# A change to a kernel

A Trainium2 kernel in raw Bass. Each change is traced through the code before it is run; then its result is given, and at the end why.

## The inputs

From the reference program:

~~~python
kernel_name = 'mk_early_fusion_d4_tok_img768_r4_2c52f2'
~~~

The reference program's inputs, by name, type and shape:

~~~text
x: float32 [16, 3, 84, 84]
txt: float32 [16, 77, 192]
L0_tok_conv_w: float32 [192, 3, 16, 16]
L0_tok_conv_b: float32 [192]
L0_tok_pos_table: float32 [1024, 192]
L0_attn_W_qkv: float32 [576, 192]
L0_attn_b_qkv: float32 [576]
L0_ffn_ln1_g: float32 [192]
L0_ffn_ln1_b: float32 [192]
L0_ffn_qkv_w: float32 [192, 576]
L0_ffn_qkv_b: float32 [576]
L0_ffn_proj_w: float32 [192, 192]
L0_ffn_proj_b: float32 [192]
L0_ffn_ln2_g: float32 [192]
L0_ffn_ln2_b: float32 [192]
L0_ffn_gate_w: float32 [192, 8]
L0_ffn_w1: float32 [8, 192, 768]
L0_ffn_b1: float32 [8, 768]
L0_ffn_w2: float32 [8, 768, 192]
L0_ffn_b2: float32 [8, 192]
L1_attn_qkv_w: float32 [576, 192]
L1_attn_qkv_b: float32 [576]
L1_attn_ln_g: float32 [192]
L1_attn_ln_b: float32 [192]
L1_ffn_ln_gamma: float32 [192]
L1_ffn_ln_beta: float32 [192]
L1_ffn_router_w: float32 [192, 8]
L1_ffn_w1: float32 [8, 192, 768]
L1_ffn_w2: float32 [8, 768, 192]
L2_attn_W_q_lin: float32 [192, 192]
L2_attn_b_q_lin: float32 [192]
L2_attn_W_k_lin: float32 [192, 192]
L2_attn_b_k_lin: float32 [192]
L2_attn_W_v_lin: float32 [192, 192]
L2_attn_b_v_lin: float32 [192]
L2_attn_W_q_loc: float32 [192, 192]
L2_attn_b_q_loc: float32 [192]
L2_attn_W_k_loc: float32 [192, 192]
L2_attn_b_k_loc: float32 [192]
L2_attn_W_v_loc: float32 [192, 192]
L2_attn_b_v_loc: float32 [192]
L2_attn_W_out: float32 [192, 192]
L2_attn_b_out: float32 [192]
L2_attn_W_g1: float32 [576, 192]
L2_attn_b_g1: float32 [192]
L2_attn_W_g2: float32 [192, 192]
L2_attn_b_g2: float32 [192]
L2_attn_gamma1: float32 [192]
L2_attn_beta1: float32 [192]
L2_ffn_P: float32 [8, 192, 16]
L2_ffn_C: float32 [8, 64, 16]
L2_ffn_W1: float32 [8, 64, 16, 32]
L2_ffn_b1: float32 [8, 64, 32]
L2_ffn_W2: float32 [8, 64, 32, 16]
L2_ffn_b2: float32 [8, 64, 16]
L2_ffn_G1: float32 [128, 64]
L2_ffn_g1b: float32 [64]
L2_ffn_G2: float32 [64, 192]
L2_ffn_g2b: float32 [192]
L3_attn_w_attn: float32 [192, 576]
L3_attn_w_proj: float32 [192, 192]
L3_attn_b_proj: float32 [192]
L3_ffn_gate_weight: float32 [16, 192]
L3_ffn_Wg: float32 [16, 768, 192]
L3_ffn_Wu: float32 [16, 768, 192]
L3_ffn_Wd: float32 [16, 192, 768]
L3_ffn_Ws_g: float32 [384, 192]
L3_ffn_Ws_u: float32 [384, 192]
L3_ffn_Ws_d: float32 [192, 384]
~~~

## The kernel

This version passes the check below. Parts that the changes do not touch are left out, as marked.

~~~python
from contextlib import ExitStack
import concourse.bass as bass
from concourse import mybir
B = 16
L = 102
NP = 25
D = 192
C = 2
K = D // C
H = 12
HD = D // H
RG = 4
HT = H // RG
HP = 32
T = B * L
CONV_K = 6
GB = 4
G = B // GB
NG = GB * L
PADS = 6
EPS = 1e-5
E01 = 8
F = 768
FM = F // 128
NS = 8
NR = 16
NM = 64
KEEP = 4
MT = NM // 4
PAIRS = ((1, 1), (1, 2), (2, 1), (2, 2), (1, 3), (3, 1), (2, 3), (3, 2))
HALF = B // 2
E3 = 16
CAP = T * 2 // E3
ROUNDS = -(-CAP // 8)
# ... lines 35 to 39 left out
TILES = (2 * T + E01 * 127) // 128
# ... lines 41 to 45 left out
AX = mybir.AxisListType
# ... lines 47 to 72 left out
    at, where = 0, {}
# ... lines 74 to 80 left out
    def at(self, name, groups=1):
        rows, start, cols = self.where[name]
        view = self.tile[0:rows, start:start + cols]
        return view if groups == 1 else view.rearrange("p (a n) -> p a n", a=groups)
class Steps:
    def __init__(self, eng, sem, before=0):
        self.eng, self.sem, self.before, self.n = eng, sem, before, 0
    def done(self, ins):
        ins.then_inc(self.sem, 1)
        self.n += 1
    def wait(self):
        self.eng.wait_ge(self.sem, self.before + self.n)
SEM_BANK = 72
def fill(pe, g, bank, n):
    halves = g["pack_const"][:, 0:256].bitcast(BF16)
    for _ in range(n):
        pe.matmul(bank, halves[:, 0:128], halves[:, :], start=True, stop=True)
# ... lines 98 to 109 left out
    def sb(self, name, shape, dt=F32):
        return self.stack.enter_context(self.nc.sbuf_tensor(f"{self.phase}_{name}", shape, dt))
# ... lines 112 to 127 left out
        ps = g["ps"]
# ... lines 129 to 167 left out
        self.stats = m.sb(name + "_stats", [L, 2, 6])
        self.moments = m.sb(name + "_moments", [L, 2, 2])
        self.shifted = m.sb(name + "_shifted", [L, 2])
        self.rstd = m.sb(name + "_rstd", [L, 2])
        self.pause = m.sb(name + "_pause", [1, 1])
        self.neg_half = g["const"].at("neg_half")
        self.var_ready, self.rstd_ready = m.sem(name + "_var_ready"), m.sem(name + "_rstd_ready")
# ... lines 175 to 190 left out
def retention(nc, g):
# ... lines 192 to 194 left out
    ps, h = g["ps"], g["h"]
    with ExitStack() as stack:
        m = Memory(nc, g, stack, "ret")
        stats = m.sb("stats", [L, GB, 6])
        moments = m.sb("moments", [L, 2, GB, 2])
        shifted = m.sb("shifted", [L, GB])
        rstd = m.sb("rstd", [L, GB])
        z = m.sb("z", [L, 2, GB, D])
        xT = m.sb("xT", [K, 2, C, GB, L])
# ... lines 204 to 208 left out
        var_ready, rstd_ready, z_ready = m.sem("var_ready"), m.sem("rstd_ready"), m.sem("z_ready")
        xT_ps, xT_ready, qk_ps, qk_ready = m.sem("xT_ps"), m.sem("xT_ready"), m.sem("qk_ps"), m.sem("qk_ready")
# ... lines 211 to 280 left out
        def _(act):
            def turned(q, a):
                act.wait_ge(xT_ps, 2 * q + a + 1)
                act.activation(xT[:, q % 2, :, 2 * a:2 * a + 2, :].rearrange("p c b n -> p c (b n)"),
                               pair_bank(0, K)[:, 0:C * 2 * L].rearrange("p (c n) -> p c n", c=C), ACT.Copy)\
                   .then_inc(xT_ready, 1)
# ... lines 287 to 303 left out
        def _(pool):
            for q in range(G):
                pool.wait_ge(var_ready, q + 1)
                pool.tensor_tensor(rstd[:, :], shifted[:, :], g["const"].at("neg_half16")[:, 0:GB], ALU.pow)\
                    .then_inc(rstd_ready, 1)
        @block.vector
        def _(dve):
            steps = Batch(dve, dve_steps)
            def normalise(q):
# ... lines 313 to 318 left out
                dve.tensor_scalar(shifted[:, :], moments[:, q % 2, :, 1], EPS, None, ALU.add).then_inc(var_ready, 1)
                dve.wait_ge(rstd_ready, q + 1)
                for b in range(GB):
                    dve.tensor_scalar(z[:, q % 2, b, :], h[:, GB * q + b, :], moments[:, q % 2, b, 0:1],
                                      rstd[:, b:b + 1], ALU.subtract, ALU.mult).then_inc(z_ready, 1)
            def add_up(q, a):
                dve.wait_ge(o_ps, 2 * q + a + 1)
                there = h[:, GB * q + 2 * a:GB * q + 2 * a + 2, :].rearrange("p b d -> p (b d)")
                dve.tensor_tensor(there, there, pair_bank(3, L)[:, 0:2 * D], ALU.add).then_inc(added, 1)
            def values_kept(q, a):
                dve.wait_ge(v_ps, 2 * q + a + 1)
                dve.tensor_tensor(v[:, 2 * a:2 * a + 2, :], pair_bank(1, L)[:, 0:2 * D].rearrange("p (b d) -> p b d", b=2),
                                  w.at("bv").unsqueeze(1).broadcast_to([L, 2, D]), ALU.add).then_inc(v_ready, 1)
            def decayed(q):
                dve.wait_ge(s_ps, q + 1)
                dve.tensor_tensor(sT[:, :, :], pair_bank(2, L)[:, 0:NG].rearrange("p (b n) -> p b n", b=GB),
                                  w.at("decay").unsqueeze(1).broadcast_to([L, GB, L]), ALU.mult).then_inc(s_ready, 1)
# ... lines 336 to 347 left out
def softmax_attention(nc, g, phase, residual, mask=None, conv=False, project=True, dram=None, experts=None,
# ... lines 349 to 352 left out
    ps, h, x = g["ps"], g["h"], g.get("x")
    two_norms = residual != "plain"
# ... lines 355 to 359 left out
    with ExitStack() as stack:
# ... lines 361 to 364 left out
        xT = m.sb("xT", [K, 2, C, L])
# ... lines 366 to 387 left out
        z_ready, xT_ps, xT_ready = m.sem("z_ready"), m.sem("xT_ps"), m.sem("xT_ready")
# ... lines 389 to 420 left out
        def _(pe):
            def transposes(n, j):
                pe.wait_ge(z_ready, 2 * n + j + 1)
# ... lines 424 to 427 left out
            def queries_and_keys(n, j):
                pe.wait_ge(xT_ready, 2 * n + j + 1)
# ... lines 430 to 445 left out
            def out_products(i, j):
                pe.wait_ge(oT_ready, 2 * i + j + 1)
                for c in range(C):
                    last = pe.matmul(y_at(j), oT[:, j, c, :], w.at("wo", C)[:, c, :],
                                     start=(c == 0), stop=(c == C - 1))
                last.then_inc(y_ps, 1)
# ... lines 452 to 516 left out
        def _(act):
            def xT_copies(n, j):
# ... lines 519 to 529 left out
                last.then_inc(xT_ready, 1)
# ... lines 531 to 600 left out
        def _(pool):
# ... lines 602 to 618 left out
            if keep:
                pool.wait_ge(raw_loaded, 16)
                for n in range(3):
# ... lines 622 to 624 left out
                    if n < 2:
                        pool.wait_ge(parts_ready, 2 * n + 1)
                        pool.tensor_tensor(raw, raw, parts[n], ALU.subtract).then_inc(parts_ready, 1)
# ... lines 628 to 639 left out
        def _(dve):
# ... lines 641 to 670 left out
            def end_last(n):
                for ins in (norm2 if two_norms else norm).apply(
                        dve, n, [(x if two_norms else h)[:, tile, :] for tile in pair(n)],
                        [z[:, j:j + 1, :] for j in range(2)]):
                    ins.then_inc(z_ready, 1)
# ... lines 676 to 720 left out
            def divide(i, j, steps):
# ... lines 722 to 727 left out
                dve.tensor_tensor(into.rearrange("p (r t n) -> p t r n", r=RG, t=HT), heads[:, :, :, 0:HD],
                                  sums.unsqueeze(3).broadcast_to([L, HT, RG, HD]), ALU.mult).then_inc(o_ready, 1)
            def add_up(i, j, steps):
                tile = ds(2 * i + j, 1)
                if project:
                    dve.wait_ge(y_ps, 2 * i + j + 1)
                    dve.tensor_tensor(y[:, j, :], y_at(j), w.at("bo"), ALU.add).then_inc(y_taken, 1)
                    dve.wait_ge(y_taken, freed + 2 * i + j + 1)
                    add = y[:, j:j + 1, :]
                else:
                    dve.wait_ge(o_ready, o_before + 2 * i + j + 1)
                    add = o[:, j:j + 1, :]
                if residual == "normed":
                    dve.tensor_tensor(x[:, tile, :], x[:, tile, :], add, ALU.add)
                else:
                    dve.tensor_tensor(h[:, tile, :], h[:, tile, :], add, ALU.add)
# ... lines 744 to 786 left out
def gated_fusion(nc, g):
    w = g["l2a"]
    ident = g["const"].at("ident")
    ps, h, x, xT, o = g["ps"], g["h"], g["x"], g["xT_all"], g["o_all"]
    with ExitStack() as stack:
# ... lines 792 to 801 left out
        gate = m.sb("gate", [L, GB, D])
# ... lines 803 to 813 left out
        fused_ready, fT_ps, fT_ready, y_ps, y_added = (
            m.sem("fused_ready"), m.sem("fT_ps"), m.sem("fT_ready"), m.sem("y_ps"), m.sem("y_added"))
# ... lines 816 to 824 left out
        def four(q):
            return slice(q * GB, (q + 1) * GB)
        @block.tensor
        def _(pe):
# ... lines 829 to 858 left out
            def mix_transposes(q):
                pe.wait_ge(lin_o_ready, q + 1)
                if q:
                    pe.wait_ge(y_added, q)
                for n in range(2):
                    for c in range(C):
                        for b in range(GB):
                            src = lin_o[:, q % 2, b, :] if n == 0 else o[:, q * GB + b, :]
                            last = pe.transpose(ps[0:K, 0, n * C + c, b * L:(b + 1) * L], src[:, c * K:(c + 1) * K],
                                                ident[0:L, 0:L])
                        last.then_inc(mixT_ps, 1)
# ... lines 870 to 877 left out
            def gate_products(q):
                pe.wait_ge(hid_ready, 2 * (q + 1))
                for b in range(GB):
                    for c in range(C):
                        last = pe.matmul(rows_at(0, 2, b), hidT[:, c, b * L:(b + 1) * L], w.at("wg2", C)[:, c, :],
                                         start=(c == 0), stop=(c == C - 1))
                last.then_inc(gate_ps, 1)
            def fused_transposes(q):
                pe.wait_ge(fused_ready, q + 1)
                for c in range(C):
                    for b in range(GB):
                        last = pe.transpose(ps[0:K, 0, c, b * L:(b + 1) * L], fused[:, b, c * K:(c + 1) * K],
                                            ident[0:L, 0:L])
                    last.then_inc(fT_ps, 1)
            def out_products(q):
                pe.wait_ge(fT_ready, 2 * (q + 1))
                for b in range(GB):
                    for c in range(C):
# ... lines 896 to 919 stand in the diff
                for n, bias in enumerate(("lin_bq", "lin_bk")):
                    for c in range(C):
                        act.wait_ge(lin_ps, 4 * q + n * C + c + 1)
# ... lines 923 to 935 left out
            def mix_copies(q):
                for n in range(2 * C):
                    act.wait_ge(mixT_ps, 4 * q + n + 1)
                    act.activation(mixT[:, n, :], ps[0:K, 0, n, 0:NG], ACT.Copy).then_inc(mixT_ready, 1)
# ... lines 940 to 944 left out
            def gate_sigmoids(q):
                act.wait_ge(gate_in, q + 1)
                act.activation(gate[:, :, :], gate[:, :, :], ACT.Sigmoid).then_inc(gate_open, 1)
            def fused_copies(q):
# ... lines 949 to 968 stand in the diff
        @block.vector
        def _(dve):
            steps = Batch(dve, dve_steps)
# ... lines 972 to 988 left out
            def lin_results(q):
                dve.wait_ge(lin_o_ps, q + 1)
                for n in range(2):
                    last = dve.tensor_scalar(lin_d[:, 2 * n:2 * n + 2].unsqueeze(2), pair_at(1, 0, n, D + 1)[:, :, D:D + 1],
# ... lines 993 to 998 left out
                    dve.wait_ge(mixT_ps, 4 * (q - 1))
                for n in range(2):
                    last = dve.tensor_tensor(lin_o[:, q % 2, 2 * n:2 * n + 2, :], pair_at(1, 0, n),
                                             lin_d[:, 2 * n:2 * n + 2].unsqueeze(2).broadcast_to([L, 2, D]), ALU.mult)
                last.then_inc(lin_o_ready, 1)
            def differences(q):
                steps.done(dve.tensor_tensor(diff[:, :, :], lin_o[:, q % 2, :, :], o[:, four(q), :], ALU.subtract))
            def gates(q):
                dve.wait_ge(gate_ps, q + 1)
                for n in range(2):
                    last = dve.tensor_tensor(gate[:, 2 * n:2 * n + 2, :], pair_at(0, 2, n),
                                             w.at("bg2").unsqueeze(1).broadcast_to([L, 2, D]), ALU.add)
                last.then_inc(gate_in, 1)
            def fuse(q):
                dve.wait_ge(gate_open, q + 1)
                steps.wait()
                steps.done(dve.tensor_tensor(diff[:, :, :], diff[:, :, :], gate[:, :, :], ALU.mult))
# ... lines 1016 to 1018 left out
                dve.tensor_tensor(fused[:, :, :], diff[:, :, :], o[:, four(q), :], ALU.add).then_inc(fused_ready, 1)
            def base(q):
                steps.done(dve.tensor_tensor(h[:, four(q), :], h[:, four(q), :], x[:, four(q), :], ALU.add))
                steps.wait()
                steps.done(dve.tensor_tensor(h[:, four(q), :], h[:, four(q), :],
                                             w.at("bo").unsqueeze(1).broadcast_to([L, GB, D]), ALU.add))
            def add_up(q):
                dve.wait_ge(y_ps, q + 1)
                steps.wait()
                for n in range(2):
                    pair = slice(q * GB + 2 * n, q * GB + 2 * n + 2)
# ... lines 1030 to 1051 stand in the diff
        g["o_all"] = stack.enter_context(nc.sbuf_tensor("o_all", [L, B, D], F32))
        softmax_attention(nc, g, "l2a", "keep", mask="band", project=False, dram=dram, experts="l1")
        gated_fusion(nc, g)
class Batch:
    def __init__(self, eng, sem):
        self.eng, self.sem, self.n = eng, sem, 0
    def done(self, ins):
        ins.then_inc(self.sem, 1)
        self.n += 1
    def wait(self):
        self.eng.wait_ge(self.sem, self.n)
def routed_experts(nc, g, dram, phase, pack, func, two_norms):
    w, const = g[pack], g["const"]
    ident, iota = const.at("ident"), const.at("iota")
    bias = "b2" in g["down_fields"][phase]
    ps, h, x = g["ps"], g["h"], g["x"]
    xs, ys = g["xs"], g["ys"]
    width = g["down_width"][phase]
    NE = B * E01
# ... lines 1071 to 1081 stand in the diff
        best = m.sb("best", [L, B, 8])
        place = m.sb("place", [L, B, 8], U32)
        placef = m.sb("placef", [L, B, 2])
# ... lines 1085 to 1088 left out
        picked = m.sb("picked", [L, B, 2, E01])
        both = m.sb("both", [L, B, E01])
        before = [m.sb(f"before{n}", [L, 8 + B, E01]) for n in range(2)]
        held = m.sb("held", [L, E01])
        enough = m.sb("enough", [L, E01, 13])
        tiles_of = [m.sb(f"tiles_of{n}", [L, 4 + E01]) for n in range(2)]
# ... lines 1095 to 1103 left out
        passed = m.sb("passed", [1, TILES, E01])
        ownerf = m.sb("ownerf", [1, TILES])
        owner = m.sb("owner", [1, TILES], mybir.dt.int32)
# ... lines 1107 to 1117 left out
        var_ready, rstd_ready = m.sem("var_ready"), m.sem("rstd_ready")
        z_ready, xT_ps, xT_ready = m.sem("z_ready"), m.sem("xT_ps"), m.sem("xT_ready")
        logits_ps, gap_ready, ratio_ready = m.sem("logits_ps"), m.sem("gap_ready"), m.sem("ratio_ready")
        both_ready, count_ps, slot_ready = m.sem("both_ready"), m.sem("count_ps"), m.sem("slot_ready")
        owner_ready = m.sem("owner_ready")
# ... lines 1123 to 1126 left out
        x_before = 16 * (TILES // 3) * earlier
# ... lines 1128 to 1132 left out
        block = stack.enter_context(nc.Block())
        def down_at(expert, name):
            start, cols = g["down_fields"][phase][name]
# ... lines 1136 to 1143 stand in the diff
            return ps[:, 0, 2 * (i % 2) + half, 0:3 * 128]
        def y_bank(i):
            return ps[:, 1, 2 + i % 2, 0:D]
        @block.sync
        def _(sp):
# ... lines 1149 to 1159 left out
            sp.wait_ge(z_ready, B)
            sp.dma_start(xs.rearrange("(b t) d -> t b d", b=B), z[:, 0:B, :]).then_inc(z_stored, 16)
            sp.wait_ge(owner_ready, 1)
            for i in range(3):
                load_up(i)
            for i in range(TILES):
                if i + 3 < TILES:
                    load_up(i + 3)
                if i:
                    store(i - 1)
            store(TILES - 1)
            for j in range(2):
# ... lines 1172 to 1180 stand in the diff
                if i >= 3:
                    pool.wait_ge(xtT_ps, i - 2)
                pool.indirect_dma_start(xt[:, i % 3, :], None, xs,
# ... lines 1184 to 1186 left out
        def _(pe):
# ... lines 1188 to 1207 left out
            def down_products(i, expert):
# ... lines 1209 to 1211 left out
                wd = down_at(expert, "w")
                for t in range(FM):
                    last = pe.matmul(y_bank(i), hidden[:, i % 2, t, :], wd[:, t * D:(t + 1) * D],
# ... lines 1215 to 1221 stand in the diff
                    pe.wait_ge(z_ready, q * GB + b + 1)
                    for c in range(C):
# ... lines 1224 to 1241 stand in the diff
            pe.matmul(ps[0:L, 1, 1, NE:2 * NE], const.at("earlier"), flat, start=True, stop=True)\
              .then_inc(count_ps, 1)
            pe.wait_ge(named_ready, 1)
            for n in range(2 * B):
                if n % 8 == 0:
                    pe.wait_ge(at_row_ready, n // 8 + 1)
                last = pe.matmul(ps[:, 1, 2, 0:2 * TILES], at_row[:, n, :],
# ... lines 1249 to 1252 left out
            pe.wait_ge(owner_ready, 1)
            pe.wait_ge(down_loaded, 16 * E01)
# ... lines 1255 to 1263 left out
        def _(act):
            for q in range(G):
# ... lines 1266 to 1269 left out
                last.then_inc(xT_ready, 1)
            act.wait_ge(gap_ready, 1)
            act.activation(ratio[:, :], gap[:, :], ACT.Exp).then_inc(ratio_ready, 1)
            if bias:
                act.wait_ge(owner_ready, 1)
                act.wait_ge(down_loaded, 16 * E01)
# ... lines 1276 to 1288 left out
                        last = act.activation(hidden[:, i % 2, 3 * half:3 * half + 3, :].rearrange("p t n -> p (t n)"),
                                              hid_bank(i, half), func)
                    last.then_inc(hid_ready, 1)
# ... lines 1292 to 1330 stand in the diff
            steps.done(dve.tensor_tensor(picked[:, :, :, :].rearrange("p b k e -> p (b k) e"),
                                         iota[:, 0:E01].unsqueeze(1).broadcast_to([L, 2 * B, E01]),
                                         placef[:, :, :].rearrange("p b k -> p (b k)").unsqueeze(2)
                                         .broadcast_to([L, 2 * B, E01]), ALU.is_equal))
# ... lines 1335 to 1353 left out
            steps.done(dve.tensor_tensor(enough[:, :, :], held[:, :].unsqueeze(2).broadcast_to([L, E01, 13]),
                                         iota[:, 0:13].unsqueeze(1).broadcast_to([L, E01, 13]), ALU.is_gt))
            steps.wait()
            steps.done(dve.tensor_reduce(tiles_of[0][:, 4:4 + E01], enough[:, :, :], AX.X, ALU.add))
            for n, far in enumerate((1, 2, 4)):
                steps.wait()
                steps.done(dve.tensor_tensor(tiles_of[(n + 1) % 2][:, 4:4 + E01], tiles_of[n % 2][:, 4:4 + E01],
                                             tiles_of[n % 2][:, 4 - far:4 + E01 - far], ALU.add))
            steps.wait()
            steps.done(dve.scalar_tensor_tensor(rank[:, :, :],
# ... lines 1364 to 1378 stand in the diff
            steps.wait()
            steps.done(dve.tensor_reduce(slotf[:, :, :].rearrange("p b k -> p (b k)"),
                                         where[:, :, :, :].rearrange("p b k e -> p (b k) e"), AX.X, ALU.add))
# ... lines 1382 to 1389 left out
            steps.done(dve.tensor_tensor(at_tile[:, :, :], iota[:, 0:TILES].unsqueeze(1).broadcast_to([L, 2 * B, TILES]),
                                         splitf[:, 0, :].unsqueeze(2).broadcast_to([L, 2 * B, TILES]), ALU.is_equal))
            steps.wait()
            dve.tensor_tensor(named[:, :, 0, :], at_tile[:, :, :],
                              const.at("sample").unsqueeze(2).broadcast_to([L, 2 * B, TILES]), ALU.mult)
            dve.tensor_scalar(named[:, :, 1, :], at_tile[:, :, :], const.at("token"), None, ALU.mult)\
               .then_inc(named_ready, 1)
            for n in range(0, 2 * B, 8):
# ... lines 1398 to 1403 stand in the diff
            dve.scalar_tensor_tensor(tokens[:, :], token_sums[:, 0:TILES], float(L), token_sums[:, TILES:2 * TILES],
                                     ALU.mult, ALU.add).then_inc(tokens_ready, 1)
            def rows_turned(i):
# ... lines 1407 to 1409 left out
                for c in range(C):
                    last = dve.tensor_scalar(xtT[:, i % 2, c, :], turned(i)[:, c * 128:(c + 1) * 128],
                                             w.at("g")[:, c:c + 1], w.at("b")[:, c:c + 1], ALU.mult, ALU.add)
# ... lines 1413 to 1425 left out
            if bias:
                dve.wait_ge(owner_ready, 1)
                dve.wait_ge(down_loaded, 16 * E01)
# ... lines 1429 to 1434 left out
def sub_gates(nc, g, dram, sub, base):
    w = g["l2f"]
    ident = g["const"].at("ident")
    ps, h = g["ps"], g["h"]
# ... lines 1439 to 1441 left out
    with ExitStack() as stack:
        m = Memory(nc, g, stack, f"l2g{base}")
        stats = m.sb("stats", [L, HALF, 6])
        moments = m.sb("moments", [L, HALF, 2])
        shifted = m.sb("shifted", [L, HALF])
        rstd = m.sb("rstd", [L, HALF])
        z = m.sb("z", [L, GB, D])
        xT = m.sb("xT", [K, 2, C * L])
# ... lines 1450 to 1453 left out
        best = m.sb("best", [L, NS, 8])
        kept = m.sb("kept", [L, HALF, NS, 8])
# ... lines 1456 to 1461 left out
        gate = m.sb("gate", [L, 2, NS, NM])
# ... lines 1463 to 1466 left out
        var_ready, rstd_ready, z_ready = m.sem("var_ready"), m.sem("rstd_ready"), m.sem("z_ready")
        xT_ps, xT_ready, sT_ps, sT_ready = m.sem("xT_ps"), m.sem("xT_ready"), m.sem("sT_ps"), m.sem("sT_ready")
# ... lines 1469 to 1522 left out
        def _(pool):
            pool.wait_ge(var_ready, 1)
            pool.tensor_tensor(rstd[:, :], shifted[:, :], g["const"].at("neg_half16")[:, 0:HALF], ALU.pow)\
                .then_inc(rstd_ready, 1)
        @block.tensor
        def _(pe):
            def turn_rows(n):
                pe.wait_ge(z_ready, n + 1)
                if n >= 2:
                    pe.wait_ge(z1_left, n - 1)
                for c in range(C):
                    last = pe.transpose(zT_at(n)[:, c * L:(c + 1) * L], z[:, n % GB, c * K:(c + 1) * K], ident[0:L, 0:L])
                last.then_inc(xT_ps, 1)
            def project(n):
                pe.wait_ge(xT_ready, n + 1)
# ... lines 1538 to 1591 left out
        def _(act):
            def turned(n):
# ... lines 1594 to 1596 left out
                act.activation(xT[:, n % 2, :], zT_at(n), ACT.Copy).then_inc(xT_ready, 1)
# ... lines 1598 to 1673 left out
        def _(dve):
# ... lines 1675 to 1684 left out
            dve.tensor_scalar(shifted[:, :], moments[:, :, 1], EPS, None, ALU.add).then_inc(var_ready, 1)
            def normed(n):
                if n >= GB:
                    dve.wait_ge(xT_ps, n - GB + 1)
                dve.tensor_scalar(z[:, n % GB, :], h[:, base + n, :], moments[:, n, 0:1], rstd[:, n:n + 1],
                                  ALU.subtract, ALU.mult).then_inc(z_ready, 1)
            def z_first_left(n):
# ... lines 1692 to 1694 left out
                dve.tensor_tensor(z_left[:, n % 2, :], sT_at(n), z_parts[:, 0, n, :], ALU.subtract).then_inc(z1_left, 1)
# ... lines 1696 to 1699 left out
            def g_first_left(n):
# ... lines 1701 to 1703 left out
                dve.tensor_tensor(g_left[:, :, :], gT_at(n).rearrange("p (a n) -> p a n", a=4),
                                  g_parts[:, n // GB, 0, :, n % GB, :], ALU.subtract).then_inc(g1_left, 1)
            def g_third(n):
                dve.wait_ge(g2_ready, n + 1)
                dve.tensor_tensor(g_parts[:, n // GB, 2, :, n % GB, :], g_left[:, :, :],
                                  g_parts[:, n // GB, 1, :, n % GB, :], ALU.subtract).then_inc(g3_ready, 1)
            def fews(c):
                mine = kept[:, c * GB:(c + 1) * GB, :, :].rearrange("p b s k -> p (b s) k")
                dve.tensor_tensor(few[:, :, :], mine[:, :, 0:KEEP], mine[:, :, 0:1].broadcast_to([L, GB * NS, KEEP]),
                                  ALU.subtract).then_inc(few_ready, 1)
# ... lines 1714 to 1727 left out
            dve.wait_ge(rstd_ready, 1)
# ... lines 1729 to 1731 left out
            for n in range(HALF):
# ... lines 1733 to 1742 left out
                dve.tensor_scalar(minus[:, n % 2, :], best[:, :, 0], -1.0, None, ALU.mult).then_inc(minus_ready, 1)
# ... lines 1744 to 1761 left out
                dve.scalar_tensor_tensor(gate[:, n % 2, :, :], marked[:, :, 0:NM], MARK, expo[:, :, :],
                                         ALU.is_ge, ALU.mult).then_inc(gate_ready, 1)
# ... lines 1764 to 1770 left out
def sub_experts(nc, g, sub, base):
    w = g["l2f"]
    ps, comb = g["ps"], sub["comb"]
# ... lines 1774 to 1778 left out
    ups, gates, kept = 4, 3, 6
    order = [(2 * r + half, t, r) for half in range(2) for t in range(MT) for r in range(RG)]
    with ExitStack() as stack:
# ... lines 1782 to 1796 left out
        def _(pe):
# ... lines 1798 to 1802 left out
            def gates_spread(n, q):
                s, t, r = order[n]
                pe.wait_ge(gated_ready, tiles * q + ago(gates, n) + 1 + kept)
                pe.matmul(gate_bank(n), spread[:, t % 8, :], gs[:, 2 * (s % 2) + t // 8, r, ds(q * GB, GB), :],
                          start=True, stop=True).then_inc(gate_ps, 1)
            def second(n, q):
                if n % per_half == 0:
                    pe.wait_ge(comb_ready, 2 * q + n // per_half + 1)
                pe.wait_ge(gated_ready, kept + tiles * q + n + RG)
# ... lines 1812 to 1817 left out
            with pe.Fori(0, chunks) as q:
                up_products(0, q)
                for n in range(tiles):
                    if n + 1 < tiles:
                        up_products(n + 1, q)
                    gates_spread(n, q)
# ... lines 1824 to 1829 stand in the diff
            with act.Fori(0, chunks) as q:
                for n, (s, t, r) in enumerate(order):
                    act.wait_ge(up_ps, tiles * q + n + 1)
                    act.wait_ge(gated_ready, tiles * q + ago(kept, n) + 1 + kept)
                    act.activation(hidden[:, n % kept, :], up_bank(n), ACT.Gelu_apprx_tanh,
                                   bias=w.at("b1")[:, s * MT + t:s * MT + t + 1]).then_inc(hid_ready, 1)
        @block.vector
        def _(dve):
            dve.sem_inc(gated_ready, kept)
            dve.sem_inc(comb_ready, 1)
            with dve.Fori(0, chunks) as q:
                def add_sums(half):
# ... lines 1842 to 1846 left out
                    dve.tensor_tensor(part, part, per_sum[:, half, ds(q * GB, GB), :], ALU.mult).then_inc(comb_ready, 1)
# ... lines 1848 to 1855 left out
def sub_output(nc, g, sub):
    w = g["l2f"]
    ps, h, comb = g["ps"], g["h"], sub["comb"]
    with ExitStack() as stack:
        m = Memory(nc, g, stack, "l2o")
        hT = m.sb("hT", [64, 2, L])
        y = m.sb("y", [L, 2, D])
        h_ps, h_ready, y_ps, y_ready, added = m.sem("h_ps"), m.sem("h_ready"), m.sem("y_ps"), m.sem("y_ready"), m.sem("added")
# ... lines 1864 to 1869 stand in the diff
                    for half in range(2):
                        last = pe.matmul(ps[0:64, j, 1, 0:L], w.at("g1", 2)[:, half, :], comb[:, half, ds(2 * i + j, 1), :],
                                         start=(half == 0), stop=(half == 1))
# ... lines 1873 to 1899 left out
        def sb(name, shape, dt=F32):
            return stack.enter_context(nc.sbuf_tensor("sub_" + name, shape, dt))[:]
# ... lines 1902 to 1911 left out
def chosen_feed_forward(nc, g, dram, out):
    w = g["l3f"]
    ident = g["const"].at("ident")
    ps, h = g["ps"], g["h"]
# ... lines 1916 to 1918 left out
    with ExitStack() as stack:
        m = Memory(nc, g, stack, "l3c")
        x = m.sb("x", [L, B, D])
        xT = m.sb("xT", [K, C, B, L])
        stats = m.sb("stats", [L, B, 6])
        moments = m.sb("moments", [L, B, 2])
        shifted = m.sb("shifted", [L, B])
        rstd = m.sb("rstd", [L, B])
        score = m.sb("score", [2 * E3, T // 2])
        value = m.sb("value", [2 * E3, ROUNDS * 8])
        place = m.sb("place", [2 * E3, ROUNDS * 8], U32)
# ... lines 1930 to 1950 left out
        norm_steps, var_ready, rstd_ready, z_ready = m.sem("norm_steps"), m.sem("var_ready"), m.sem("rstd_ready"), m.sem("z_ready")
        xT_ps, xT_ready = m.sem("xT_ps"), m.sem("xT_ready")
# ... lines 1953 to 1973 left out
        def _(sp):
# ... lines 1975 to 1988 left out
            sp.wait_ge(z_ready, B)
# ... lines 1990 to 1998 left out
        def _(pe):
            for q in range(G):
                if q >= 2:
                    pe.wait_ge(xT_ready, 2 * (q - 1))
                for b in range(GB):
                    pe.wait_ge(z_ready, q * GB + b + 1)
# ... lines 2005 to 2008 left out
            for q in range(G // 2):
                pe.wait_ge(xT_ready, 2 * (q + 3))
# ... lines 2011 to 2088 left out
        def _(act):
            for q in range(G):
                act.wait_ge(xT_ps, q + 1)
                for c in range(C):
                    act.activation(xT[:, c, q * GB:(q + 1) * GB, :], z_bank(q, c).rearrange("p (b n) -> p b n", b=GB),
                                   ACT.Copy).then_inc(xT_ready, 1)
# ... lines 2095 to 2126 left out
        def _(pool):
            pool.wait_ge(var_ready, 1)
            pool.tensor_tensor(rstd[:, :], shifted[:, :], g["const"].at("neg_half16"), ALU.pow).then_inc(rstd_ready, 1)
            for q in range(G):
                for t in range(SM):
# ... lines 2132 to 2134 left out
                    pool.tensor_tensor(hidden[:, q % 2, t, :], act_gate[:, q % 2, t, :], act_up[:, q % 2, t, :],
                                       ALU.mult).then_inc(hidden_ready, 1)
# ... lines 2137 to 2162 left out
        def _(dve):
            norms = Batch(dve, norm_steps)
            for b in range(B):
                norms.done(dve.bn_stats(stats[:, b, :], h[:, b, :]))
            norms.wait()
            for b in range(B):
                norms.done(dve.bn_aggr(moments[:, b, :], stats[:, b, :]))
            norms.wait()
            dve.tensor_scalar(shifted[:, :], moments[:, :, 1], EPS, None, ALU.add).then_inc(var_ready, 1)
            dve.wait_ge(rstd_ready, 1)
            for b in range(B):
                dve.tensor_scalar(x[:, b, :], h[:, b, :], moments[:, b, 0:1], rstd[:, b:b + 1],
                                  ALU.subtract, ALU.mult).then_inc(z_ready, 1)
# ... lines 2176 to 2217 left out
            for e in range(E3):
                for t in range(FM):
# ... lines 2220 to 2223 left out
                    dve.tensor_tensor(expert_hidden[:, e % 2, t, :, :].rearrange("p a n -> p (a n)"),
                                      expert_gate[:, n % 4, :], up_bank(n)[:, 2 * L:4 * L], ALU.mult).then_inc(up_used, 1)
# ... lines 2226 to 2231 left out
             "ps": stack.enter_context(nc.psum_tensor("ps", [128, 2, 4, 512], F32)),
# ... lines 2233 to 2307 left out
    steps = np.arange(L)
# ... lines 2309 to 2404 left out
~~~

## The check

Each version is built for the chip and then run in the instruction-level simulator with its race detector on. The run must end, and the outputs must be finite and agree with the reference within bounds. A version can fail by a data race, a semaphore race, a deadlock, NaN or inf, wrong values, a read of memory that it has not written, or a refusal by the build. The simulator fills memory that was never written with NaN and refuses most reads of bytes that still belong to an earlier tile.

## Change 1, to the kernel above

~~~diff
--- before.py
+++ after.py
@@ -896,24 +896,23 @@
                         last = pe.matmul(rows_at(0, 2, b), fT[:, c, b * L:(b + 1) * L], w.at("wo", C)[:, c, :],
                                          start=(c == 0), stop=(c == C - 1))
                 last.then_inc(y_ps, 1)
-            for q in range(G + 1):
+            for q in range(G + 2):
                 if q < G:
                     lin_products(q)
-                if q:
-                    mix_transposes(q - 1)
+                if q >= 2:
+                    fused_transposes(q - 2)
+                    out_products(q - 2)
                 if q < G:
                     lin_values(q)
-                if q:
+                if 1 <= q <= G:
+                    mix_transposes(q - 1)
                     gate_hidden(q - 1)
                 if q < G:
                     lin_scores(q)
-                if q:
+                if 1 <= q <= G:
                     gate_products(q - 1)
                 if q < G:
                     lin_outputs(q)
-                if q:
-                    fused_transposes(q - 1)
-                    out_products(q - 1)
         @block.scalar
         def _(act):
             def lin_copies(q):
@@ -949,20 +948,20 @@
                 for c in range(C):
                     act.wait_ge(fT_ps, 2 * q + c + 1)
                     act.activation(fT[:, c, :], ps[0:K, 0, c, 0:NG], ACT.Copy).then_inc(fT_ready, 1)
-            for q in range(G + 1):
+            for q in range(G + 2):
                 if q < G:
                     lin_copies(q)
-                if q:
-                    mix_copies(q - 1)
+                if q >= 2:
+                    fused_copies(q - 2)
                 if q < G:
                     lin_exponentials(q)
-                if q:
+                if 1 <= q <= G:
+                    mix_copies(q - 1)
                     hidden(q - 1)
                 if q < G:
                     score_copies(q)
-                if q:
+                if 1 <= q <= G:
                     gate_sigmoids(q - 1)
-                    fused_copies(q - 1)
         @block.gpsimd
         def _(pool):
             pool.memset(lin_v[:, :, D:D + 1], 1.0).then_inc(ones_ready, 1)
@@ -1030,22 +1029,24 @@
                     last = dve.tensor_tensor(h[:, pair, :], h[:, pair, :], pair_at(0, 2, n), ALU.add)
                 last.then_inc(y_added, 1)
             dve.wait_ge(ones_ready, 1)
-            for q in range(G + 1):
+            for q in range(G + 2):
                 if q < G:
                     lows(q)
-                if q:
+                if 1 <= q <= G:
                     differences(q - 1)
+                if q >= 2:
+                    add_up(q - 2)
+                if 1 <= q <= G:
                     base(q - 1)
                 if q < G:
                     values(q)
                     features(q)
-                if q:
+                if 1 <= q <= G:
                     gates(q - 1)
                 if q < G:
                     lin_results(q)
-                if q:
+                if 1 <= q <= G:
                     fuse(q - 1)
-                    add_up(q - 1)
 def local_and_linear(nc, g, dram):
     with ExitStack() as stack:
         g["xT_all"] = stack.enter_context(nc.sbuf_tensor("xT_all", [K, C, B + 2, L], F32))
@@ -1071,11 +1072,15 @@
     with ExitStack() as stack:
         m = Memory(nc, g, stack, phase)
         neg_half = const.at("neg_half16")
-        stats = m.sb("stats", [L, B, 6])
-        moments = m.sb("moments", [L, B, 2])
-        shifted = m.sb("shifted", [L, B])
-        rstd = m.sb("rstd", [L, B])
+        norms = 1 + two_norms
+        stats = m.sb("stats", [L, norms, B, 6])
+        moments = m.sb("moments", [L, norms, B, 2])
+        shifted = m.sb("shifted", [L, norms, B])
+        rstd = m.sb("rstd", [L, norms, B])
         z0 = x
+        order = [(0, q) for q in range(G)]
+        if two_norms:
+            order = [(0, 0), (0, 1), (1, 0), (0, 2), (1, 1), (0, 3), (1, 2), (1, 3)]
         z = g["rows_z"]
         xT = m.sb("xT", [K, C, B * L])
         logits = m.sb("logits", [L, B, E01])
@@ -1136,8 +1141,12 @@
             return down[:, ds(expert, 1), start:start + cols].squeeze(1)
         def expert_of(eng, i):
             return eng.value_load(owner[0:1, i:i + 1], min_val=0, max_val=E01 - 1)
+        def four(q):
+            return slice(q * GB, (q + 1) * GB)
         def z_bank(q, c):
             return ps[0:K, 0, 2 * (q % 2) + c, 0:NG]
+        def logits_at(q):
+            return ps[0:L, 1, q, 0:GB * E01]
         def turned(i):
             return ps[0:K, 1, i % 2, 0:C * 128]
         def hid_bank(i, half):
@@ -1172,9 +1181,10 @@
                 sp.wait_ge(stored[j], 16 * ((TILES + 1 - j) // 2))
         @block.gpsimd
         def _(pool):
-            for n in range(1 + two_norms):
-                pool.wait_ge(var_ready, n + 1)
-                pool.tensor_tensor(rstd[:, :], shifted[:, :], neg_half, ALU.pow).then_inc(rstd_ready, 1)
+            for at, (n, q) in enumerate(order):
+                pool.wait_ge(var_ready, at + 1)
+                pool.tensor_tensor(rstd[:, n, four(q)], shifted[:, n, four(q)], neg_half[:, 0:GB], ALU.pow)\
+                    .then_inc(rstd_ready, 1)
             pool.wait_ge(z_stored, 16)
             pool.wait_ge(tokens_ready, 1)
             for i in range(TILES):
@@ -1215,7 +1225,7 @@
                                      start=(t == 0), stop=(t == FM - 1))
                 last.then_inc(y_ps, 1)
             fill(pe, g, ps[:, 0, 0, :], 28)
-            for q in range(G):
+            def turn_rows(q):
                 if q >= 2:
                     pe.wait_ge(xT_ready, q - 1)
                 for b in range(GB):
@@ -1224,18 +1234,19 @@
                         last = pe.transpose(z_bank(q, c)[:, b * L:(b + 1) * L], z[:, q * GB + b, c * K:(c + 1) * K],
                                             ident[0:L, 0:L])
                 last.then_inc(xT_ps, 1)
-                if q:
-                    pe.wait_ge(xT_ready, q)
-                    for b in range((q - 1) * GB, q * GB):
-                        for c in range(C):
-                            pe.matmul(ps[0:L, 1, 0, b * E01:(b + 1) * E01], xT[:, c, b * L:(b + 1) * L],
-                                      w.at("gate", C)[:, c, :], start=(c == 0), stop=(c == C - 1))
-            pe.wait_ge(xT_ready, G)
-            for b in range((G - 1) * GB, B):
-                for c in range(C):
-                    last = pe.matmul(ps[0:L, 1, 0, b * E01:(b + 1) * E01], xT[:, c, b * L:(b + 1) * L],
-                                     w.at("gate", C)[:, c, :], start=(c == 0), stop=(c == C - 1))
-            last.then_inc(logits_ps, 1)
+            def gate_products(q):
+                pe.wait_ge(xT_ready, q + 1)
+                for b in range(GB):
+                    for c in range(C):
+                        last = pe.matmul(logits_at(q)[:, b * E01:(b + 1) * E01],
+                                         xT[:, c, (q * GB + b) * L:(q * GB + b + 1) * L],
+                                         w.at("gate", C)[:, c, :], start=(c == 0), stop=(c == C - 1))
+                last.then_inc(logits_ps, 1)
+            turn_rows(0)
+            for q in range(G):
+                if q + 1 < G:
+                    turn_rows(q + 1)
+                gate_products(q)
             pe.wait_ge(both_ready, 1)
             flat = both[:, :, :].rearrange("p b e -> p (b e)")
             pe.matmul(ps[0:L, 1, 1, 0:NE], const.at("ones"), flat, start=True, stop=True)
@@ -1292,39 +1303,73 @@
         @block.vector
         def _(dve):
             steps = Batch(dve, dve_steps)
-            def normalise_all(n, src, dst, each):
-                for b in range(B):
-                    steps.done(dve.bn_stats(stats[:, b, :], src[:, b, :]))
+            residual = z0 if two_norms else x
+            source, result_of = ([h, z0], [z0, z]) if two_norms else ([x], [z])
+            def spread_of(n, q):
+                for b in range(q * GB, (q + 1) * GB):
+                    steps.done(dve.bn_stats(stats[:, n, b, :], source[n][:, b, :]))
                 steps.wait()
-                for b in range(B):
-                    steps.done(dve.bn_aggr(moments[:, b, :], stats[:, b, :]))
+                for b in range(q * GB, (q + 1) * GB):
+                    steps.done(dve.bn_aggr(moments[:, n, b, :], stats[:, n, b, :]))
                 steps.wait()
-                dve.tensor_scalar(shifted[:, :], moments[:, :, 1], EPS, None, ALU.add).then_inc(var_ready, 1)
-                dve.wait_ge(rstd_ready, n + 1)
-                for b in range(B):
-                    each(dve.tensor_scalar(dst[:, b, :], src[:, b, :], moments[:, b, 0:1], rstd[:, b:b + 1],
-                                           ALU.subtract, ALU.mult))
+                dve.tensor_scalar(shifted[:, n, four(q)], moments[:, n, four(q), 1], EPS, None, ALU.add)\
+                   .then_inc(var_ready, 1)
+            def scaled(n, q):
+                dve.wait_ge(rstd_ready, order.index((n, q)) + 1)
+                for b in range(q * GB, (q + 1) * GB):
+                    ins = dve.tensor_scalar(result_of[n][:, b, :], source[n][:, b, :], moments[:, n, b, 0:1],
+                                            rstd[:, n, b:b + 1], ALU.subtract, ALU.mult)
+                    if n == norms - 1:
+                        ins.then_inc(z_ready, 1)
+                    else:
+                        steps.done(ins)
+                if n < norms - 1:
+                    steps.wait()
+            def kept(q):
+                steps.done(dve.tensor_tensor(h[:, four(q), :], h[:, four(q), :], residual[:, four(q), :], ALU.add))
+            def two_best(q):
+                dve.wait_ge(logits_ps, q + 1)
+                steps.done(dve.tensor_copy(logits[:, four(q), :].rearrange("p b e -> p (b e)"), logits_at(q)))
+                steps.wait()
+                for b in range(q * GB, (q + 1) * GB):
+                    last = dve.max(best[:, b, :], logits[:, b, :])
+                steps.done(last)
+                steps.wait()
+                for b in range(q * GB, (q + 1) * GB):
+                    last = dve.max_index(place[:, b, :], best[:, b, :], logits[:, b, :])
+                steps.done(last)
             for n in range(2):
                 dve.memset(before[n][:, 0:8, :], 0.0)
                 steps.done(dve.memset(tiles_of[n][:, 0:4], 0.0))
-            residual = x
             if two_norms:
-                normalise_all(0, h, z0, steps.done)
-                steps.wait()
-                residual = z0
-            normalise_all(int(two_norms), residual, z, lambda ins: ins.then_inc(z_ready, 1))
-            steps.done(dve.tensor_tensor(h[:, 0:B, :], h[:, 0:B, :], residual[:, 0:B, :], ALU.add))
-            dve.wait_ge(logits_ps, 1)
-            steps.done(dve.tensor_copy(logits[:, :, :].rearrange("p b e -> p (b e)"), ps[0:L, 1, 0, 0:NE]))
-            steps.wait()
-            for b in range(B):
-                last = dve.max(best[:, b, :], logits[:, b, :])
-            steps.done(last)
-            steps.wait()
+                spread_of(0, 0)
+                spread_of(0, 1)
+                scaled(0, 0)
+                spread_of(1, 0)
+                for q in range(1, G):
+                    if q + 1 < G:
+                        spread_of(0, q + 1)
+                    scaled(0, q)
+                    spread_of(1, q)
+                    scaled(1, q - 1)
+                    if q >= 2:
+                        kept(q - 2)
+                scaled(1, G - 1)
+                kept(G - 2)
+            else:
+                spread_of(0, 0)
+                for q in range(G):
+                    if q + 1 < G:
+                        spread_of(0, q + 1)
+                    scaled(0, q)
+                    if q:
+                        kept(q - 1)
+            two_best(0)
+            two_best(1)
+            two_best(2)
+            kept(G - 1)
+            two_best(3)
             dve.tensor_tensor(gap[:, :], best[:, :, 1], best[:, :, 0], ALU.subtract).then_inc(gap_ready, 1)
-            for b in range(B):
-                last = dve.max_index(place[:, b, :], best[:, b, :], logits[:, b, :])
-            steps.done(last)
             steps.wait()
             steps.done(dve.tensor_copy(placef[:, :, :], place[:, :, 0:2]))
             steps.wait()
@@ -1364,15 +1409,6 @@
                                                 tiles_of[1][:, 3:3 + E01].unsqueeze(1).broadcast_to([L, B, E01]), 128.0,
                                                 rank[:, :, :], ALU.mult, ALU.add))
             steps.wait()
-            steps.done(dve.tensor_tensor(passed[:, :, :], iota[0:1, 0:TILES].unsqueeze(2).broadcast_to([1, TILES, E01]),
-                                         tiles_of[1][0:1, 4:4 + E01].unsqueeze(1).broadcast_to([1, TILES, E01]),
-                                         ALU.is_ge))
-            steps.wait()
-            steps.done(dve.tensor_reduce(ownerf[:, :], passed[:, :, :], AX.X, ALU.add))
-            steps.wait()
-            steps.done(dve.tensor_scalar(ownerf[:, :], ownerf[:, :], float(E01 - 1), None, ALU.min))
-            steps.wait()
-            dve.tensor_copy(owner[:, :], ownerf[:, :]).then_inc(owner_ready, 1)
             for k in range(2):
                 last = dve.tensor_tensor(where[:, :, k, :], picked[:, :, k, :], rank[:, :, :], ALU.mult)
             steps.done(last)
@@ -1398,6 +1434,15 @@
                 dve.tensor_tensor(at_row[:, n:n + 8, :], iota.unsqueeze(1).broadcast_to([L, 8, 128]),
                                   splitf[:, 1, n:n + 8].unsqueeze(2).broadcast_to([L, 8, 128]), ALU.is_equal)\
                    .then_inc(at_row_ready, 1)
+            steps.done(dve.tensor_tensor(passed[:, :, :], iota[0:1, 0:TILES].unsqueeze(2).broadcast_to([1, TILES, E01]),
+                                         tiles_of[1][0:1, 4:4 + E01].unsqueeze(1).broadcast_to([1, TILES, E01]),
+                                         ALU.is_ge))
+            steps.wait()
+            steps.done(dve.tensor_reduce(ownerf[:, :], passed[:, :, :], AX.X, ALU.add))
+            steps.wait()
+            steps.done(dve.tensor_scalar(ownerf[:, :], ownerf[:, :], float(E01 - 1), None, ALU.min))
+            steps.wait()
+            dve.tensor_copy(owner[:, :], ownerf[:, :]).then_inc(owner_ready, 1)
             dve.wait_ge(tokens_ps, 1)
             dve.tensor_copy(token_sums[:, :], ps[:, 1, 2, 0:2 * TILES]).then_inc(sums_kept, 1)
             dve.wait_ge(sums_kept, 1)
@@ -1824,6 +1869,8 @@
                     if n % RG == RG - 1 and n > RG:
                         second(n - 2 * RG + 1, q)
                 second(tiles - RG, q)
+            if base:
+                fill(pe, g, ps[:, 0, 0, :], 6)
         @block.scalar
         def _(act):
             act.sem_inc(hid_ready, ups)
@@ -1864,6 +1911,7 @@
         block = stack.enter_context(nc.Block())
         @block.tensor
         def _(pe):
+            fill(pe, g, ps[:, 1, 0, :], 8)
             with pe.Fori(0, B // 2) as i:
                 for j in range(2):
                     pe.wait_ge(h_ready, 2 * i + j + 1)
~~~

### Trace

1. The hunks in order.
 - gated_fusion tensor queue: G + 2 trips; `fused_transposes` and `out_products` move to trip q+2, before `lin_values`; `mix_transposes` moves behind `lin_values`. Half 0 banks 0 to 3; fused_ready, fT_ps, fT_ready, y_ps, y_added, mixT_ps.
 - gated_fusion scalar queue: `fused_copies(q - 2)`, then exponentials, then `mix_copies(q - 1)`. mixT, fT.
 - gated_fusion vector queue: `add_up(q - 2)` between `differences(q - 1)` and `base(q - 1)`. h, diff, fused.
 - routed_experts buffers: stats, moments, shifted, rstd gain a norms dimension; new `order`, `four`, `logits_at`.
 - gpsimd: eight or four pow instructions instead of two or one.
 - routed_experts tensor queue: logits in half 1, banks 0 to 3; logits_ps counts to 4.
 - routed_experts vector queue: norms and top two by quarter; the owner chain moves behind at_row.
 - sub_experts and sub_output: `fill` into (0,0) when base is nonzero, and into (1,0).

2. Trips, G = 4, q = 0..5. At q = 2 the tensor queue runs lin_products(2), fused_transposes(0), out_products(0), lin_values(2), mix_transposes(1), gate_hidden(1), lin_scores(2), gate_products(1), lin_outputs(2). At q = 4 only stages 2 and 3 of the tail remain; at q = 5 only fused(3) and out(3), with fused_copies(3) and add_up(3). Each stage runs once for each quarter on all three queues.

3. Do half 0 banks collide? fused_transposes(0) overwrites banks 0 and 1 after `pe.wait_ge(fused_ready, q + 1)`. The earlier gate_products(0) waited hid_ready 2, which follows the mixed rows' hidden stage. out_products(0) writes banks 2 and 3; gates(0) read them before fuse(0) on the vector queue, and fused_ready follows. mix_transposes(1) writes all four banks: `pe.wait_ge(y_added, q)` asks 1, so add_up(0) has read banks 2 and 3, and out_products waited `fT_ready, 2 * (q + 1)`, so fused_copies(0) has left banks 0 and 1. No collision among the printed accesses. The banks of lin_values and gate_hidden stand in left-out lines.

4. Is `fused`, a single buffer, rewritten under the transposes? fuse(1) at trip 2 follows add_up(0) on the vector queue. add_up(0) waits y_ps 1, which out_products(0) raises after the transposes; the Trainium skill's tensor-engine page states that matmuls complete in program order. So the reads are finished. fT is rewritten by fused_copies(1) after fT_ps 3, which follows out_products(0). mixT likewise: mixT_ps for quarter 1 follows gate_hidden(0).

5. Same-engine reads. differences(1) reads lin_o written by lin_results(1), with lows(2) and fuse(0) between. For q = 1, differences(0) follows lin_results(0) with only lows(1) between, in the same sequence as before the change; the body of lows is left out. What the change takes from between is add_up(0), whose own `steps.wait()` covered nothing after fuse(0)'s counted multiply. Lines 1016 to 1018, between that multiply and the add that reads it, are left out, and the add must wait on it; that wait would cover lin_results(1), issued earlier. h: base(0) at trip 1 counts its second add, and add_up(0) at trip 2 does `steps.wait()` first. h quarters differ between add_up(0) and base(1).

6. Can the new order lock? At trip 2 mix_transposes(1) needs add_up(0), which needs y_ps 1 from out_products(0), issued earlier by the tensor queue, which needs fused_copies(0), placed after lin_copies(2). lin_copies(2) needs lin_products(2), issued first. gates(1) needs gate_products(1), behind lin_scores(2); values(2) and features(2) precede gates(1) on the vector queue. lin_results(2) waits mixT_ps 4, raised at trip 1. sigmoid(1) follows score_copies(2), which follows lin_scores(2). No cycle in the printed waits.

7. Var order in routed_experts with two norms. The vector queue issues spread (0,0), (0,1), then (1,0); q = 1: (0,2), (1,1); q = 2: (0,3), (1,2); q = 3: (1,3). This equals `order` entry by entry. With one norm it is (0,0), (0,1), (0,2), (0,3), again equal. gpsimd therefore raises rstd_ready to `order.index((n, q)) + 1` for the right quarter. scaled(0,0) waits 1, scaled(1,0) waits 3, scaled(1,3) waits 8, all after the matching spread is issued.

8. Are the inputs settled? spread waits between bn_stats, bn_aggr and the EPS add. scaled(0,q) counts each write to z0 and ends with `steps.wait()`, so spread(1,q) reads landed rows. kept(q) adds z0 to h after scaled(0,q) and the h reads. kept runs 0, 1, 2 and finally `kept(G - 1)`. With one norm kept covers 0 to 2 in the loop and 3 afterwards. z_ready rises in sample order to B = 16, as `pe.wait_ge(z_ready, q * GB + b + 1)` and the sync queue expect.

9. Shapes. `shifted[:, n, four(q)]` is [L, 4], `moments[:, n, four(q), 1]` [L, 4], `neg_half[:, 0:GB]` [L, 4]: all SBUF, legal on gpsimd. The slice of logits flattens to [L, 32], equal to logits_at. Growth with two norms is 384 + 128 + 64 + 64 = 640 bytes a partition, small.

10. Logits banks. turn_rows(2) waits xT_ready 1, turn_rows(3) waits 2; gate_products(q) waits q + 1. Does `start=True` for a later sample damage an earlier one in the bank? The Trainium skill's PSUM page says the flag clears bits, not data, and each two-matmul group closes before the next opens. two_best(q) reads bank q after logits_ps q + 1; the tensor queue writes other banks meanwhile. Counts into (1,1) come after both_ready; tokens into (1,2), turned and y banks come later still. `gap` reads best after the `steps.wait()` following the last max of two_best(3). The max_index count is caught by the wait before placef.

11. Owner chain. The `steps.wait()` before `where` stays, so rank has landed. passed reads tiles_of[1], settled by earlier waits. The tensor queue waits named_ready and at_row_ready before owner_ready; the vector queue raises both first and waits tokens_ps only afterwards. The sync queue stores z before its owner wait. No printed dependency of at_row on owner appears.

12. Fill in sub_experts. Does any engine still read (0,0)? The last `second(tiles - RG, q)` waits gated_ready at kept + tiles*q + 124 + 4, the last of 128 tiles, which follows the gated product of hidden and gate. That covers an up or gate bank. A sum bank at (0,0) would still be read by add_sums; its address is left out. With four up banks, three gate banks and eight in all, the sums have the remaining one; its place is not printed. In sub_output the fill opens the block and is followed by matmuls of the same queue; no other reader precedes them. Its operand is the constant that routed_experts already fills from.

13. Weighing. No printed line gives a fault. The riskiest new access is mix_transposes(q - 1) over banks just used by the delayed output product; `pe.wait_ge(y_added, q)` with the fT_ready wait closes it. Next is the fill at (0,0), open only in its left-out bank address. The forecast is that the version passes, with a data race as the residual risk.

Verdict before the run: it passes the check (chance of passing: 84 in 100).

### Result

The version failed with a data race.

~~~text
RaceCondition: Single-core race (core 0)
WRITE(l2b_diff) without proper synchronization with prior op READ(l2b_diff) which is DVE instruction #1828, but this WRITE is only synchronized with DVE instructions through #1827.
Prior Instruction I-13521 : DVE TensorTensor wait:S[l2b_dve_steps]>=8 out=[dt.float32@l2b_fused_set:[[768, 102], [1, 768]]] in=[dt.float32@l2b_diff_set:[[768, 102], [1, 768]], dt.float32@o_all_set:[[3072, 102], [1, 768]]] op=AluOpType.add  update:S[l2b_fused_ready]++1
Current Instruction I-13524 : DVE TensorTensor out=[dt.float32@l2b_diff_set:[[768, 102], [1, 768]]] in=[dt.float32@l2b_lin_o_set+768:[[1536, 102], [1, 768]], dt.float32@o_all_set+768:[[3072, 102], [1, 768]]] op=AluOpType.subtract  update:S[l2b_dve_steps]++1
~~~

## Trying a fix

The message pairs two vector instructions on the single buffer `diff`. I-13521, DVE instruction #1828, is the add of fuse(0): it reads `diff` and raises fused_ready. I-13524 is the subtraction of differences(1), as `lin_o` offset 768 shows; its ordering reaches only #1827. Before the change, add_up(0) followed fuse(0), and its y_ps wait followed fused_ready through fused_transposes(0) and out_products(0). The line `add_up(q - 2)` now stands after `differences(q - 1)`, so nothing waits for that read. Quarters 2 and 3 have the same gap. The repair must order differences(q) after the add of fuse(q - 1), whose count is fused_ready q. A wait inside `differences` does that and leaves the delayed `add_up` where the change put it.

~~~diff
--- before.py
+++ after.py
@@ -1002,4 +1002,6 @@
                 last.then_inc(lin_o_ready, 1)
             def differences(q):
+                if q:
+                    dve.wait_ge(fused_ready, q)
                 steps.done(dve.tensor_tensor(diff[:, :, :], lin_o[:, q % 2, :, :], o[:, four(q), :], ALU.subtract))
             def gates(q):
~~~

fuse(q - 1) raises fused_ready to q earlier in the same vector queue, so the wait cannot lock and covers every rewrite of `diff`; quarter 0 has no earlier reader. No count or space changes. The other buffers printed in gated_fusion keep waits. What remains is a fault that this one hid, chiefly the fill at (0,0) in sub_experts, whose sum bank is left out, or a bank of a left-out stage. A pass is likely. Chance of passing: 83 in 100.

The patched version passed the check.

The run confirms that ordering `differences(q)` after the add of `fuse(q - 1)` cures the race; on a chip the patched version was not run. Every moved stage stays. What is given up: the vector queue must see that add complete before the subtraction, with at most `lows` between (the trip at q = 4, which runs `differences(3)`, has no `lows`). Placing `add_up(q - 2)` before `differences(q - 1)` would also order the pair, but would undo part of the new sequence.

## Why change 1 failed

The deciding rule comes from the check's message: on the vector engine too, a write to bytes that its instruction does not itself read needs a wait or an explicit drain that covers an earlier instruction's read of them. The add in `fuse` raises `fused_ready`, not `dve_steps`, so `steps.wait()` does not count it.

The Trainium skill's PSUM page calls the vector queue strict FIFO, and its vector-engine page reports stale reads after an unawaited write on that engine. That measurement is of a read after a write, here the order is reversed, so harm on a chip is unclear.

The trace in hindsight. Step 5 went wrong. It took up `differences(1)` only as a reader of `lin_o` and never as the writer of `diff`. It said, rightly, that the moved call's "own `steps.wait()` covered nothing after fuse(0)'s counted multiply", but it overlooked the other wait in `add_up`, the one on y_ps.

Step 4 asked the rewrite question for `fused`, `fT` and `mixT`, but not for `diff`, which the same printed add reads. Listing the accesses to `diff` over trips 1 and 2 would have shown the gap.

Step 13's "No printed line gives a fault" is false with it. The access that it ranked riskiest, `mix_transposes`, is not what the run reported. The fill that it ranked second stands untouched in the patched version.

To carry over. When a call is moved later on an engine's queue, list each wait inside it and every buffer reused between the old place and the new. A read whose instruction raises another semaphore than the step counter is not covered by `steps.wait()` unless a later counted instruction of the same engine is waited for.
